# A change to a kernel

A Trainium2 kernel in raw Bass. Each change is traced through the code before it is run; then its result is given, and at the end why.

## The inputs

From the reference program:

~~~python
kernel_name = 'mk_macaron_d1_jaxref_r8_01b902'
~~~

The reference program's inputs, by name, type and shape:

~~~text
L0_attn_x: float32 [1, 1024, 256]
L0_attn_ln1_g: float32 [256]
L0_attn_ln1_b: float32 [256]
L0_attn_ln2_g: float32 [256]
L0_attn_ln2_b: float32 [256]
L0_attn_tm_g: float32 [256]
L0_attn_tm_b: float32 [256]
L0_attn_time_decay: float32 [256]
L0_attn_time_first: float32 [256]
L0_attn_Wk: float32 [256, 256]
L0_attn_Wv: float32 [256, 256]
L0_attn_Wr: float32 [256, 256]
L0_attn_Wo: float32 [256, 256]
L0_attn_bo: float32 [256]
L0_attn_cm_g: float32 [256]
L0_attn_cm_b: float32 [256]
L0_attn_Wck: float32 [256, 1024]
L0_attn_Wcv: float32 [1024, 256]
L0_attn_Wcr: float32 [256, 256]
L0_ffn_norm1_w: float32 [256]
L0_ffn_norm2_w: float32 [256]
L0_ffn_wq: float32 [256, 2048]
L0_ffn_wk: float32 [256, 512]
L0_ffn_wv: float32 [256, 512]
L0_ffn_wo: float32 [2048, 256]
L0_ffn_gate_w: float32 [256, 8]
L0_ffn_w1: float32 [8, 256, 512]
L0_ffn_w3: float32 [8, 256, 512]
L0_ffn_w2: float32 [8, 512, 256]
~~~

## The kernel

This version passes the check below. Parts that the changes do not touch are left out, as marked.

~~~python
from contextlib import ExitStack
import numpy as np
import concourse.bass as bass
from concourse import mybir
F32 = mybir.dt.float32
F32R = mybir.dt.float32r
BF16 = mybir.dt.bfloat16
I32 = mybir.dt.int32
U32 = mybir.dt.uint32
ALU = mybir.AluOpType
ACT = mybir.ActivationFunctionType
AX = mybir.AxisListType
P = 128
T, D = 1024, 256
NT, DC = T // P, D // P
HEADS, KVH, HD = 16, 4, 128
REP = HEADS // KVH
E, F = 8, 512
FC = F // P
TOPK = 2
NS = (TOPK * T + E * (P - 1)) // P
RI = 1024
IC = RI // P
HALF = 512
SCALE = float(1.0 / np.sqrt(HD))
EPS, EPS_RWKV = 1e-5, 1e-12
BIG = 1e30
THETA = 1000000.0
RES = 2
TURNS = NT * (NT + 1) // 2
SOFT = NT * REP
def turns_before(i):
    return i * (i + 1) // 2
def group_order(more):
    steps = {}
    def add(engine, step, us, place, *before):
        steps[step] = (engine, us, place, [x for x in before if x in steps])
# ... lines 38 to 65 left out
        before = [(what, *blocks[n - 1][:2]) for what in ("project", "crossed", "straight", "rotated")] if n else [None] * 4
# ... lines 67 to 89 left out
        for step, (engine, us, at, before) in steps.items():
# ... lines 91 to 103 left out
        engine, us, _, _ = steps[step]
# ... lines 105 to 109 left out
SLACK = {"PE": 0.1, "ACT": 0.1, "DVE": 0.1, "Pool": 0.1}
def slot_users(order):
    found, n, last = {}, 0, [None, None]
    for step in order["PE"]:
        if step[0] in ("scores", "project"):
            found[step] = (n % 2, n // 2, last[n % 2])
            last[n % 2] = step
            n += 1
    return found, n // 2
_first = [("k", 0), ("q0", 0), ("q0", 1), ("q0", 2), ("q0", 3), ("k", 1)]
def staggered(*lags):
    return [(what, *_first[n - lag]) for n in range(len(_first) + max(lag for _, lag in lags))
            for what, lag in lags if 0 <= n - lag < len(_first)]
FIRST = {
# ... lines 124 to 129 left out
C_KEY, C_THR, C_BEFORE, C_SLOT = 0, 8, 72, 136
C_ALL = C_SLOT + NS * E
def constants():
# ... lines 133 to 136 left out
    ident = np.eye(P, dtype=np.float32)
    r = np.arange(P)
    mask = np.where(r[None, :] <= r[:, None], 0.0, -BIG).astype(np.float32)
    before = (r[:, None] < r[None, :]).astype(np.float32)
# ... lines 141 to 143 left out
    small[:, C_THR:C_THR + E * E] = np.tile(P * e, E)
    small[:, C_BEFORE:C_BEFORE + E * E] = (e[None, :] < e[:, None]).ravel()
    small[:, C_SLOT:] = np.repeat(np.arange(NS), E)
    left = np.tile((T - 1 - np.arange(T, dtype=np.float32))[None, :], (P, 1))
# ... lines 148 to 153 left out
def macaron(nc, a, out, scratch):
    xs_dram, ys_dram, xsave_dram = scratch
    with ExitStack() as ctx:
        def sb(name, shape, dt=F32, c=ctx):
            return c.enter_context(nc.sbuf_tensor(name, shape, dt))
        def sem(name):
            return ctx.enter_context(nc.semaphore(name))
        ps = ctx.enter_context(nc.psum_tensor("ps", [P, 8, 512], F32))
        h = sb("h", [P, NT, D])
        rope = sb("rope", [P, 2, T])
        probs = sb("probs", [P, 2, REP, T])
        flat = probs[:].rearrange("p a b t -> p (a b t)")
        x = flat[:, 0:NT * D].rearrange("p (t d) -> p t d", t=NT)
        y = flat[:, NT * D:2 * NT * D].rearrange("p (t d) -> p t d", t=NT)
        back = flat[:, 2 * NT * D:].rearrange("p (k t d) -> p k t d", k=2, t=NT)
        kT = flat[:, 2 * NT * D:].rearrange("p (i t) -> p i t", i=IC)
        zeros = flat[:, 2 * NT * D:].rearrange("p (n d) -> p n d", d=D)
        square = sb("square", [P, 3, P])
        ident, upper = square[:, 0, :], square[:, 2, :]
        square16 = sb("square16", [P, 2, P], BF16)
        ones = sb("ones", [P, P])
        small = sb("small", [P, C_ALL])
        cols = sb("cols", [P, 2, 8])
        gate = sb("gate", [P, DC, E])
        stats = sb("stats", [P, NT, 6])
        meanvar = sb("meanvar", [P, NT, 2])
        mean = sb("mean", [P, NT])
        var = sb("var", [P, 2, NT])
        std = sb("std", [P, 2, NT])
# ... lines 183 to 188 left out
            w_in = sb("w_in", [P, DC, REP * HD + 2 * HD], c=phase)
# ... lines 190 to 200 left out
        with ExitStack() as phase:
            experts = sb("experts", [P, E, 3 * DC * F], c=phase)
# ... lines 203 to 206 left out
            xs = sb("xs", [P, 2, D], c=phase)
            xsT = sb("xsT", [P, 2, DC, P], c=phase)
            gated = sb("gated", [P, 2, F], c=phase)
            hid = sb("hid", [P, 2, F], c=phase)
            hidT = sb("hidT", [P, 2, FC, P], c=phase)
            ys = sb("ys", [P, 2, D], c=phase)
            logits = sb("logits", [P, NT, E], c=phase)
            work = sb("work", [P, NT, E], c=phase)
            pick = sb("pick", [P, 2, NT, E], c=phase)
            both = sb("both", [P, NT, E], c=phase)
            top = sb("top", [P, 2, NT], c=phase)
            key = sb("key", [P, NT], c=phase)
            wts = sb("wts", [P, 2, NT], c=phase)
            count = sb("count", [P, E], c=phase)
            cube = sb("cube", [P, NS, E], c=phase)
            tiles = sb("tiles", [P, E], c=phase)
            first = sb("first", [P, E], c=phase)
            slotf = sb("slotf", [P, 2, NT], c=phase)
            slot = sb("slot", [P, 2, NT], U32, c=phase)
# ... lines 226 to 246 left out
        leftv = flat[:, NT * D:NT * D + T]
        N1, N2, TMG, TMB, CMG, CMB, TF, TD = range(8)
        S = {}
        for name in (
            "square_in consts_in experts_in x_in cols_in zeros_set zeros_out qkv_in wo_in rwkv_in left_in saved x_back stored "
            "h_ready owner_ready dve_step consts_ready var_ready std_ready y_ready turned xT_ready "
            "w_split wo_split projected_qk projected_v cross_ready straight_ready rotated qk_ready v_high v_low "
            "sines_in qk_sum qk_high "
            "tokT_high tokT_low scores_ready max_ready exp_done rowinv_ready pool_step "
            "turn_done probsT_high probsT_low pv_done attnT_high attnT_low out_ps out_added xT_clear "
            "logits_ps routing_ps routed pick_ready scattered gap_ready gap_exp "
            "xs_turned xsT_ready up_done silu_done hid_ready hid_turned hidT_ready down_done ys_ready "
            "mix_ready v_done decay_done decay_used vw_ready u_done u_ready r_done r_ready r_used ck_done ck_relu ck_sq "
            "cv_done cv_sig cv_used x_final"
        ).split():
            S[name] = sem(name)
        xs_in = [sem("xs_in_even"), sem("xs_in_odd")]
        ys_out = [sem("ys_out_even"), sem("ys_out_odd")]
        gathered = [sem(f"gathered_{t}") for t in range(NT)]
        PAR = [(NS + 1) // 2, NS // 2]
# ... lines 267 to 275 left out
        def chunks(name):
            return a[name].rearrange("(c p) n -> p c n", p=P)
        def column(name):
            return a[name].rearrange("(c p) -> p c", p=P)
        def softmax_n(gg, i, hd):
            return gg * SOFT + i * REP + hd
        ORDERS = {more: group_order(more)[0] for more in (True, False)}
        TURN_OF = [0, 4]
        class Group:
            def __init__(self, f, g, order):
                self.gg = f * KVH + g
                self.users, _ = slot_users(order)
                self.first = first = order is FIRST
                self.qk0 = 10 * KVH * f + (0 if first else 6 + 10 * g)
                self.qk = {}
                for step in order["PE"]:
                    if step[0] == "project" and step[1] != "v":
                        self.qk[step[1:]] = len(self.qk)
                self.v0 = 2 * (KVH * f + (0 if first else g + 1))
            def slot(self, step):
                return self.users[step][0]
            def terms(self, block):
                n = self.qk[block]
                if self.first:
                    return straight4[:, n % 4, :], crossed4[:, n % 4, :]
                return straight[:, n % 2, :], crossed[:, n % 2, :]
            def qk_n(self, block):
                return self.qk0 + self.qk[block]
        def qk_place(what, k):
            if what == "k":
                return REP * HD, k, keysT[:, :, k * HALF:(k + 1) * HALF]
            half = int(what[1])
            return k * HD, half, queriesT[:, :, k, half * HALF:(half + 1) * HALF]
        block = ctx.enter_context(nc.Block())
        @block.sync
        def _(sp):
            sp.dma_start(x, x_dram).then_inc(S["x_in"], 16)
            sp.dma_start(square[:], a["c_square"].rearrange("p (k n) -> p k n", k=3)).then_inc(S["square_in"], 16)
            def load_constants():
                for n, name in enumerate(("L0_ffn_norm1_w", "L0_ffn_norm2_w", "L0_attn_tm_g", "L0_attn_tm_b",
                                          "L0_attn_cm_g", "L0_attn_cm_b", "L0_attn_time_first", "L0_attn_time_decay")):
                    with nc.allow_non_contiguous_dma(reason="256 single features"):
                        sp.dma_start(cols[:, :, n], column(name)).then_inc(S["cols_in"], 16)
                sp.dma_start(rope[:], a["c_rope"].rearrange("p (k t) -> p k t", k=2)).then_inc(S["consts_in"], 16)
                sp.dma_start(small[:], a["c_small"]).then_inc(S["consts_in"], 16)
                sp.dma_start(gate[:], chunks("L0_ffn_gate_w")).then_inc(S["consts_in"], 16)
            def load_expert(e):
                sp.dma_start(w1[:, e], a["L0_ffn_w1"][e].rearrange("(c p) n -> p c n", p=P)).then_inc(S["experts_in"], 16)
                sp.dma_start(w3[:, e], a["L0_ffn_w3"][e].rearrange("(c p) n -> p c n", p=P)).then_inc(S["experts_in"], 16)
                sp.dma_start(w2[:, e], a["L0_ffn_w2"][e].rearrange("(c p) n -> p c n", p=P)).then_inc(S["experts_in"], 16)
            def attention_weights(f):
                def load(g, first=False):
                    gg = f * KVH + g
                    sp.dma_start(w_in[:, :, 0:REP * HD], wq_d[:, :, bass.ds(g, 1), :]).then_inc(S["qkv_in"], 16)
                    sp.dma_start(w_in[:, :, REP * HD:REP * HD + HD], wk_d[:, :, bass.ds(g, 1), :]).then_inc(S["qkv_in"], 16)
                    sp.dma_start(w_in[:, :, REP * HD + HD:], wv_d[:, :, bass.ds(g, 1), :]).then_inc(S["qkv_in"], 16)
                    if first:
                        load_constants()
                    sp.dma_start(wo_in[:], wo_d[:, bass.ds(g, 1), :, :]).then_inc(S["wo_in"], 16)
# ... lines 335 to 338 left out
                with sp.Fori(1, KVH) as g:
                    sp.wait_ge(S["w_split"], 2 * (f * KVH + g))
                    sp.wait_ge(S["wo_split"], 2 * (f * KVH + g))
                    load(g)
            def load_xs(f, k, par, n):
                sp.dma_start(xs[:, par, :], xs_tiles[:, bass.ds(2 * k + par, 1), :]).then_inc(xs_in[par], 16)
            def store_ys(f, k, par):
                sp.wait_ge(S["ys_ready"], NS * f + 2 * k + par + 1)
                sp.dma_start(ys_tiles[:, bass.ds(2 * k + par, 1), :], ys[:, par, :]).then_inc(ys_out[par], 16)
            def moe(f):
                sp.wait_ge(S["out_ps"], 2 * NT * KVH * (f + 1))
                for e in range(RES, E):
                    load_expert(e)
                sp.dma_start(x, x_dram if f == 0 else xsave).then_inc(S["x_back"], 16)
                if f == 0:
                    for tile, src in ((Wv, "L0_attn_Wv"), (Wr, "L0_attn_Wr"), (Wo, "L0_attn_Wo"),
                                      (Wck, "L0_attn_Wck"), (Wcv, "L0_attn_Wcv"), (Wcr, "L0_attn_Wcr")):
                        sp.dma_start(tile[:], chunks(src)).then_inc(S["rwkv_in"], 16)
                    for n, name in enumerate(("ln1_g", "ln1_b", "ln2_g", "ln2_b", "bo")):
                        sp.dma_start(rows[:, n, :], a["L0_attn_" + name].rearrange("(a d) -> a d", a=1)
                                     .broadcast_to([P, D])).then_inc(S["rwkv_in"], 16)
                sp.wait_ge(S["scattered"], 16 * 16 * (f + 1))
                for par in range(2):
                    load_xs(f, 0, par, 0)
                with sp.Fori(0, (NS - 3) // 2) as k:
                    for par in range(2):
                        sp.wait_ge(S["xs_turned"], NS * f + 2 * k + par + 1)
                        load_xs(f, k + 1, par, 0)
                        store_ys(f, k, par)
                k = (NS - 3) // 2
                sp.wait_ge(S["xs_turned"], NS * f + 2 * k + 1)
                load_xs(f, k + 1, 0, 0)
                store_ys(f, k, 0)
                store_ys(f, k, 1)
                store_ys(f, k + 1, 0)
            attention_weights(0)
            moe(0)
            sp.wait_ge(S["turned"], 3 * NT)
            sp.dma_start(leftv, a["c_left"]).then_inc(S["left_in"], 16)
            sp.wait_ge(S["x_final"], 1)
# ... lines 379 to 388 left out
        def _(pool):
# ... lines 390 to 394 left out
            pool.dma_start(xs_tiles[:, 16:NS, :], zeros[:, 0:NS - 16, :]).then_inc(S["zeros_out"], 16)
            pool.wait_ge(S["consts_ready"], 1)
            pool.wait_ge(S["consts_in"], 16 * 3)
            def split(g_n, dst, src, arrived, need, signal):
                pool.wait_ge(S[arrived], need * (g_n + 1))
                one = ones[:, 0:1].rearrange("p (a b) -> p a b", a=1).broadcast_to([P, src.shape[1], src.shape[2]])
                pool.tensor_tensor(dst[:, 0], src, one, ALU.mult).then_inc(S[signal], 1)
                pool.wait_ge(S[signal], 2 * g_n + 1)
                pool.tensor_tensor(dst[:, 1], src, dst[:, 0].bitcast(F32), ALU.subtract).then_inc(S[signal], 1)
            def group(f, g, order):
                grp = Group(f, g, order)
                for what, i, k in order["Pool"]:
# ... lines 407 to 437 left out
            def attention(f):
                pool.wait_ge(S["w_split"], 2 * KVH * f + 1)
                pool.tensor_tensor(w_qkv[:, 1], w_in[:], w_qkv[:, 0].bitcast(F32), ALU.subtract).then_inc(S["w_split"], 1)
                group(f, 0, FIRST)
                split(f * KVH, w_o, wo_in[:], "wo_in", 16, "wo_split")
                with pool.Fori(0, KVH - 1) as g:
                    group(f, g, ORDERS[True])
                group(f, KVH - 1, ORDERS[False])
            def moe(f):
                pool.wait_ge(S["routed"], f + 1)
                if f == 0:
                    pool.wait_ge(S["zeros_out"], 32)
                for t in range(NT):
                    for k in range(TOPK):
                        pool.indirect_dma_start(
                            out=xs_dram, out_offset=bass.IndirectOffsetOnAxis(ap=slot[:, k, t:t + 1], axis=0),
                            in_=y[:, t, :], in_offset=None).then_inc(S["scattered"], 16)
                for par in range(2):
                    pool.wait_ge(ys_out[par], 16 * (f + 1) * PAR[par])
                for t in range(NT):
                    for k in range(TOPK):
                        pool.indirect_dma_start(
                            out=back[:, k, t, :], out_offset=None, in_=ys_dram,
                            in_offset=bass.IndirectOffsetOnAxis(ap=slot[:, k, t:t + 1], axis=0)
                        ).then_inc(gathered[t], 16)
# ... lines 463 to 469 left out
            def sqrt(k=1):
                n_std[0] += 1
                act.wait_ge(S["var_ready"], n_std[0])
                act.activation(std[:, 0:k, :], var[:, 0:k, :], ACT.Sqrt).then_inc(S["std_ready"], 1)
# ... lines 474 to 513 left out
            def attention(f):
                act.wait_ge(S["qkv_in"], 48 * (KVH * f + 1))
                act.activation(w_qkv[:, 0], w_in[:], ACT.Copy).then_inc(S["w_split"], 1)
                for t in range(NT):
                    act.wait_ge(S["h_ready"], NT * f + t + 1)
                    act.activation(y[:, t, :], h[:, t, :], ACT.Copy, scale=rstd[:, 1, t:t + 1]).then_inc(S["y_ready"], 1)
                if f == 0:
                    act.wait_ge(S["cols_in"], 16 * 8)
                for t in range(NT):
                    act.wait_ge(S["turned"], NT * TURN_OF[f] + t + 1)
                    for c in range(DC):
                        last = act.activation(tokT[:, 0, c, t * P:(t + 1) * P], ps[:, 4 + t % 4, c * P:(c + 1) * P],
                                              ACT.Copy, scale=cols[:, c, N1:N1 + 1])
                    last.then_inc(S["tokT_high"], 1)
                group(f, 0, FIRST)
                if f == 0:
                    act.wait_ge(S["zeros_out"], 32)
                with act.Fori(0, KVH - 1) as g:
                    group(f, g, ORDERS[True])
                group(f, KVH - 1, ORDERS[False])
            def expert_tile(f, tau, par, turn, silu):
                n = NS * f + tau
                if turn:
                    act.wait_ge(S["hid_turned"], n)
                    act.activation(hidT[:, 1 - par].rearrange("p c n -> p (c n)"), ps[:, 6, :], ACT.Copy
                                   ).then_inc(S["hidT_ready"], 1)
                if silu:
                    act.wait_ge(S["up_done"], n + 1)
                    act.activation(gated[:, par, :], ps[:, 2 * par, :], ACT.Silu).then_inc(S["silu_done"], 1)
            def moe(f):
                sqrt()
                act.wait_ge(S["gap_ready"], f + 1)
                act.activation(key[:], key[:], ACT.Exp).then_inc(S["gap_exp"], 1)
                expert_tile(f, 0, 0, False, True)
                with act.Fori(0, (NS - 3) // 2) as k:
                    expert_tile(f, 2 * k + 1, 1, True, True)
                    expert_tile(f, 2 * k + 2, 0, True, True)
                expert_tile(f, NS - 2, 1, True, True)
                expert_tile(f, NS - 1, 0, True, True)
                expert_tile(f, NS, 1, True, False)
# ... lines 554 to 589 left out
        def _(dve):
            steps = [0]
            def link(ins):
                steps[0] += 1
                ins.then_inc(S["dve_step"], 1)
                dve.wait_ge(S["dve_step"], steps[0])
            n_std = [0]
            n_turn = [0]
            def rstds(k=1):
                n_std[0] += 1
                dve.wait_ge(S["std_ready"], n_std[0])
                link(dve.reciprocal(rstd[:, 0:k, :], std[:, 0:k, :]))
            def moments(src):
                for t in range(NT):
                    last = dve.bn_stats(stats[:, t, :], src[:, t, :])
                link(last)
                for t in range(NT):
                    last = dve.bn_aggr(meanvar[:, t, :], stats[:, t, :])
                link(last)
            def normalise(dst, src, row=0, signal=False):
                for t in range(NT):
                    last = dve.tensor_scalar(dst[:, t, :], src[:, t, :], meanvar[:, t, 0:1], rstd[:, row, t:t + 1],
                                             ALU.subtract, ALU.mult)
                    if signal:
                        last.then_inc(S["y_ready"], 1)
                if not signal:
                    link(last)
            def scale_rows(dst, src, row, signal):
                for t in range(NT):
                    last = dve.tensor_scalar(dst[:, t, :], src[:, t, :], rstd[:, row, t:t + 1], None, ALU.mult)
                    if signal:
                        last.then_inc(S["y_ready"], 1)
                if not signal:
                    link(last)
            def two_norms(eps1, eps2):
                link(dve.tensor_scalar(var[:, 0, :], meanvar[:, :, 1], eps1, None, ALU.add))
                link(dve.reciprocal(std[:, 0, :], var[:, 0, :]))
                link(dve.tensor_tensor(var[:, 1, :], meanvar[:, :, 1], std[:, 0, :], ALU.mult))
                dve.tensor_scalar(var[:, 1, :], var[:, 1, :], eps2, None, ALU.add).then_inc(S["var_ready"], 1)
                rstds(2)
            def one_norm(eps):
                dve.tensor_scalar(var[:, 0, :], meanvar[:, :, 1], eps, None, ALU.add).then_inc(S["var_ready"], 1)
                rstds()
            def take_turned(gain, bias=None):
                u0 = NT * n_turn[0]
                n_turn[0] += 1
                for t in range(NT):
                    dve.wait_ge(S["turned"], u0 + t + 1)
                    src = ps[:, 4 + t % 4, 0:D].rearrange("p (c n) -> p c n", c=DC)
                    for c in range(DC):
                        dst = xT[:, c, 1 + t * P:1 + (t + 1) * P]
                        g = cols[:, c, gain:gain + 1]
                        if bias is None:
                            last = dve.tensor_scalar(dst, src[:, c, :], g, None, ALU.mult)
                        else:
                            last = dve.tensor_scalar(dst, src[:, c, :], g, cols[:, c, bias:bias + 1], ALU.mult, ALU.add)
                    last.then_inc(S["xT_ready"], 1)
            dve.memset(ones[:], 1.0)
            dve.wait_ge(S["square_in"], 16)
            dve.tensor_copy(square16[:], square[:, 0:2, :]).then_inc(S["consts_ready"], 1)
            dve.wait_ge(S["x_in"], 16)
            def attention(f):
                moments(x)
                two_norms(EPS, EPS)
                for t in range(NT):
                    dve.tensor_scalar(h[:, t, :], x[:, t, :], meanvar[:, t, 0:1], rstd[:, 0, t:t + 1],
                                      ALU.subtract, ALU.mult).then_inc(S["h_ready"], 1)
                if f == 0:
                    dve.wait_ge(S["cols_in"], 16 * 8)
                    dve.wait_ge(S["consts_in"], 16 * 3)
                u0 = NT * n_turn[0]
                n_turn[0] += 1
                for t in range(NT):
                    dve.wait_ge(S["tokT_high"], NT * f + t + 1)
                    for c in range(DC):
                        place = slice(t * P, (t + 1) * P)
                        last = dve.scalar_tensor_tensor(
                            out=tokT[:, 1, c, place], in0=ps[:, 4 + t % 4, c * P:(c + 1) * P], scalar=cols[:, c, N1:N1 + 1],
                            in1=tokT[:, 0, c, place].bitcast(F32), op0=ALU.mult, op1=ALU.subtract)
                    last.then_inc(S["xT_ready"], 1)
                group(f, 0, FIRST)
                with dve.Fori(0, KVH - 1) as g:
                    group(f, g, ORDERS[True])
                group(f, KVH - 1, ORDERS[False])
                dve.wait_ge(S["out_added"], REP * NT * KVH * (f + 1))
            def group(f, g, order):
                grp = Group(f, g, order)
                gg = grp.gg
                for what, i, k in order["DVE"]:
# ... lines 679 to 705 left out
                    if what == "max":
                        s, w, m = 2 * grp.slot(("scores", i, k)), (i + 1) * P, (i % 2) * REP + k
                        dve.wait_ge(S["scores_ready"], softmax_n(gg, i, k) + 1)
                        dve.tensor_reduce(negmax[:, m:m + 1], ps[:, s:s + 2, :].rearrange("p b n -> p (b n)")[:, 0:w],
                                          AX.X, ALU.max, negate=True).then_inc(S["max_ready"], 1)
                    if what == "low":
                        m = turns_before(i) + k
                        dve.wait_ge(S["probsT_high"], TURNS * gg + m + 1)
                        dve.tensor_tensor(probsT[:, m % 3, 1, :], ps[:, 4 + m % 2, :], probsT[:, m % 3, 0, :].bitcast(F32),
                                          ALU.subtract).then_inc(S["probsT_low"], 1)
                    if what == "attn_low":
                        m = (i % 3) * REP
                        dve.wait_ge(S["attnT_high"], NT * gg + i + 1)
                        dve.tensor_tensor(attnT[:, i % 2, 1, :], ps[:, 6 + i % 2, :], attnT[:, i % 2, 0, :].bitcast(F32),
                                          ALU.subtract).then_inc(S["attnT_low"], 1)
                        dve.reciprocal(rowinv[:, m:m + REP], rowsum[:, m:m + REP]).then_inc(S["rowinv_ready"], 1)
                    if what == "added":
                        m = (i % 3) * REP
                        dve.wait_ge(S["rowinv_ready"], NT * gg + i + 1)
                        dve.wait_ge(S["out_ps"], 2 * (NT * gg + i) + k + 1)
                        for hd in (2 * k, 2 * k + 1):
                            if hd:
                                dve.wait_ge(S["out_added"], REP * (NT * gg + i) + hd)
                            dve.scalar_tensor_tensor(out=h[:, i, :], in0=ps[:, 6 + i % 2, (hd % 2) * D:(hd % 2 + 1) * D],
                                                     scalar=rowinv[:, m + hd:m + hd + 1], in1=h[:, i, :],
                                                     op0=ALU.mult, op1=ALU.add).then_inc(S["out_added"], 1)
            def route(f):
                bc = lambda ap: ap.rearrange("p (t o) -> p t o", o=1).broadcast_to([P, NT, E])
                keys = small[:, C_KEY:C_KEY + E].rearrange("p (o e) -> p o e", o=1).broadcast_to([P, NT, E])
                dve.wait_ge(S["logits_ps"], f + 1)
                link(dve.tensor_copy(logits[:], ps[:, 0, 0:NT * E].rearrange("p (t e) -> p t e", t=NT)))
                for k in range(TOPK):
                    src = logits if k == 0 else work
                    if k == 1:
                        link(dve.scalar_tensor_tensor(out=work[:], in0=pick[:, 0], scalar=-BIG, in1=logits[:],
                                                      op0=ALU.mult, op1=ALU.add))
                    link(dve.tensor_reduce(top[:, k, :], src[:], AX.X, ALU.max))
                    link(dve.tensor_tensor(pick[:, k], src[:], bc(top[:, k, :]), ALU.is_equal))
                    link(dve.tensor_tensor(pick[:, k], pick[:, k], keys, ALU.mult))
                    link(dve.tensor_reduce(key[:], pick[:, k], AX.X, ALU.max))
                    link(dve.tensor_tensor(pick[:, k], pick[:, k], bc(key[:]), ALU.is_equal))
                dve.tensor_tensor(both[:], pick[:, 0], pick[:, 1], ALU.add).then_inc(S["pick_ready"], 1)
                dve.tensor_tensor(key[:], top[:, 1, :], top[:, 0, :], ALU.subtract).then_inc(S["gap_ready"], 1)
                dve.wait_ge(S["gap_exp"], f + 1)
                link(dve.tensor_scalar(wts[:, 1, :], key[:], 1.0, None, ALU.add))
                link(dve.reciprocal(wts[:, 0, :], wts[:, 1, :]))
                link(dve.tensor_tensor(wts[:, 1, :], key[:], wts[:, 0, :], ALU.mult))
                dve.wait_ge(S["routing_ps"], f + 1)
                link(dve.tensor_copy(count[:], ps[:, 1, 128:128 + E]))
                sq = cube[:, 0:E, :]
                link(dve.tensor_tensor(sq, count[:].rearrange("p (e o) -> p e o", o=1).broadcast_to([P, E, E]),
                                       small[:, C_THR:C_THR + E * E].rearrange("p (e k) -> p e k", e=E), ALU.is_gt))
                link(dve.tensor_reduce(tiles[:], sq, AX.X, ALU.add))
                link(dve.tensor_tensor(sq, tiles[:].rearrange("p (o e) -> p o e", o=1).broadcast_to([P, E, E]),
                                       small[:, C_BEFORE:C_BEFORE + E * E].rearrange("p (e k) -> p e k", e=E), ALU.mult))
                link(dve.tensor_reduce(first[:], sq, AX.X, ALU.add))
                link(dve.tensor_scalar(count[:], first[:], float(P), None, ALU.mult))
                link(dve.tensor_tensor(work[:], ps[:, 1, 0:NT * E].rearrange("p (t e) -> p t e", t=NT),
                                       count[:].rearrange("p (o e) -> p o e", o=1).broadcast_to([P, NT, E]), ALU.add))
                for k in range(TOPK):
                    link(dve.tensor_tensor(pick[:, k], pick[:, k], work[:], ALU.mult))
                    link(dve.tensor_reduce(slotf[:, k, :], pick[:, k], AX.X, ALU.add))
                dve.tensor_copy(slot[:], slotf[:]).then_inc(S["routed"], 1)
                link(dve.tensor_tensor(tiles[:], tiles[:], first[:], ALU.add))
                link(dve.tensor_tensor(cube[:], small[:, C_SLOT:].rearrange("p (n e) -> p n e", n=NS),
                                       tiles[:].rearrange("p (o e) -> p o e", o=1).broadcast_to([P, NS, E]), ALU.is_ge))
                link(dve.tensor_reduce(ownerf[:], cube[:], AX.X, ALU.add))
                dve.tensor_scalar(owner[:], ownerf[:], float(E - 1), None, ALU.min).then_inc(S["owner_ready"], 1)
            def take_xs(f, tau, par):
                n = NS * f + tau
                dve.wait_ge(S["xs_turned"], n + 1)
                for c in range(DC):
                    last = dve.tensor_scalar(xsT[:, par, c, :], ps[:, 4 + par, c * P:(c + 1) * P],
                                             cols[:, c, N2:N2 + 1], None, ALU.mult)
                last.then_inc(S["xsT_ready"], 1)
            def take_hid(f, tau, par):
                dve.wait_ge(S["silu_done"], NS * f + tau + 1)
                dve.tensor_tensor(hid[:, par, :], gated[:, par, :], ps[:, 2 * par + 1, :], ALU.mult).then_inc(S["hid_ready"], 1)
            def take_ys(f, tau, par, k):
                dve.wait_ge(S["down_done"], NS * f + tau + 1)
                if not (isinstance(k, int) and PAR[par] * f + k == 0):
                    dve.wait_ge(ys_out[par], 16 * (PAR[par] * f + k))
                dve.tensor_copy(ys[:, par, :], ps[:, 7, 0:D]).then_inc(S["ys_ready"], 1)
            def moe(f):
                dve.memset(xT[:, :, 0:1], 0.0).then_inc(S["xT_clear"], 1)
                for t in range(NT):
                    last = dve.scalar_tensor_tensor(out=y[:, t, :], in0=h[:, t, :], scalar=1.0 / D, in1=h[:, t, :],
                                                    op0=ALU.mult, op1=ALU.mult, accum_out=var[:, 1, t:t + 1])
                link(last)
                dve.tensor_scalar(var[:, 0, :], var[:, 1, :], EPS, None, ALU.add).then_inc(S["var_ready"], 1)
                rstds()
                scale_rows(y, h, 0, True)
                take_turned(N2)
                route(f)
                take_xs(f, 0, 0)
                take_hid(f, 0, 0)
                take_xs(f, 1, 1)
                take_hid(f, 1, 1)
                take_xs(f, 2, 0)
                take_ys(f, 0, 0, 0)
                take_hid(f, 2, 0)
                take_xs(f, 3, 1)
                take_ys(f, 1, 1, 0)
                with dve.Fori(1, (NS - 3) // 2) as k:
                    take_hid(f, 2 * k + 1, 1)
                    take_xs(f, 2 * k + 2, 0)
                    take_ys(f, 2 * k, 0, k)
                    take_hid(f, 2 * k + 2, 0)
                    take_xs(f, 2 * k + 3, 1)
                    take_ys(f, 2 * k + 1, 1, k)
                k = (NS - 3) // 2
                take_hid(f, 2 * k + 1, 1)
                take_xs(f, 2 * k + 2, 0)
                take_ys(f, 2 * k, 0, k)
                take_hid(f, 2 * k + 2, 0)
                take_ys(f, 2 * k + 1, 1, k)
                take_ys(f, 2 * k + 2, 0, k + 1)
                dve.wait_ge(S["x_back"], 16 * (f + 1))
                for t in range(NT):
                    dve.wait_ge(gathered[t], 32 * (f + 1))
                    for k in range(TOPK):
                        link(dve.scalar_tensor_tensor(out=h[:, t, :], in0=back[:, k, t, :], scalar=wts[:, k, t:t + 1],
                                                      in1=h[:, t, :], op0=ALU.mult, op1=ALU.add))
                    last = dve.scalar_tensor_tensor(out=x[:, t, :], in0=h[:, t, :], scalar=0.5, in1=x[:, t, :],
                                                    op0=ALU.mult, op1=ALU.add)
                if f == 0:
                    link(last)
                else:
                    last.then_inc(S["x_final"], 1)
            def gain_rows(dst, k):
                for j, op in ((0, ALU.mult), (1, ALU.add)):
                    row = rows[:, k + j, :].rearrange("p (o d) -> p o d", o=1).broadcast_to([P, NT, D])
                    link(dve.tensor_tensor(dst, dst, row, op))
            def rwkv():
# ... lines 840 to 854 left out
                for n in range(4):
                    dve.wait_ge(S["v_done"], n + 1)
                    dve.wait_ge(S["decay_done"], n + 1)
                    dve.tensor_tensor_reduce(out=decay[:], in0=ps[:, n, :], in1=decay[:], scale=1.0, scalar=0.0,
                                             op0=ALU.mult, op1=ALU.add, accum_out=vsum[:, n:n + 1]).then_inc(S["decay_used"], 1)
                dve.wait_ge(S["decay_used"], 4)
                dve.wait_ge(S["mix_ready"], 2)
                link(dve.tensor_reduce(vmix[:], vsum[:].rearrange("p (c k) -> p c k", c=2), AX.X, ALU.add))
                for c in range(DC):
                    dve.tensor_scalar(vwide[:, c, :], ones[:], vmix[:, c:c + 1], None, ALU.mult).then_inc(S["vw_ready"], 1)
                dve.wait_ge(S["u_done"], 1)
                link(dve.tensor_tensor(u[:], ps[:, 0, 0:D], rows[:, 4, :], ALU.add))
# ... lines 867 to 895 left out
            attention(0)
            moe(0)
            rwkv()
            attention(1)
            moe(1)
        @block.tensor
        def _(pe):
            n_turn = [0]
            pe.wait_ge(S["consts_ready"], 1)
            def turn_tokens():
                u0 = NT * n_turn[0]
                n_turn[0] += 1
                for t in range(NT):
                    pe.wait_ge(S["y_ready"], u0 + t + 1)
                    if t >= 4:
                        pe.wait_ge(S["xT_ready"], u0 + t - 3)
                    for c in range(DC):
                        last = pe.transpose(ps[:, 4 + t % 4, c * P:(c + 1) * P], y[:, t, c * P:(c + 1) * P], ident)
                    last.then_inc(S["turned"], 1)
            def tokens(c, t):
                return xT[:, c, 1 + t * P:1 + (t + 1) * P]
            def attention(f):
                turn_tokens()
                pe.wait_ge(S["xT_ready"], NT * n_turn[0])
                group(f, 0, FIRST)
                with pe.Fori(0, KVH - 1) as g:
                    group(f, g, ORDERS[True])
                group(f, KVH - 1, ORDERS[False])
            def products(dst, lhsT, rhs, start, stop):
                pe.matmul(dst, lhsT[0], rhs[0], start=start, stop=False)
                pe.matmul(dst, lhsT[1], rhs[0], start=False, stop=False)
                return pe.matmul(dst, lhsT[0], rhs[1], start=False, stop=stop)
            def parts(tensor, *index):
                return [tensor[(slice(None), part) + index] for part in range(2)]
            def group(f, g, order):
                grp = Group(f, g, order)
                gg = grp.gg
                every = slice(None)
                for step in order["PE"]:
# ... lines 935 to 946 left out
                    if what == "project" and i == "v":
                        if k == 0:
                            pe.wait_ge(S["w_split"], 2 * (gg + (2 if order is not FIRST else 1)))
                        for t in range(4 * k, 4 * k + 4):
                            dst = ps[:, 2 * s, (t % 4) * HD:(t % 4 + 1) * HD]
# ... lines 952 to 955 left out
                    elif what == "project":
                        pe.wait_ge(S["w_split"], 2 * (gg + (1 if i == "q1" or order is FIRST else 2)))
                        col, half, _ = qk_place(i, k)
                        for c in range(DC):
# ... lines 960 to 976 left out
                    if what == "turn":
# ... lines 978 to 982 left out
                        for hd in range(REP):
                            last = pe.transpose(ps[:, 4 + m % 2, hd * P:(hd + 1) * P],
                                                probs[:, i % 2, hd, k * P:(k + 1) * P], ident)
                        last.then_inc(S["turn_done"], 1)
                    if what == "values":
                        m = turns_before(i) + k
                        pe.wait_ge(S["probsT_low"], TURNS * gg + m + 1)
                        if k == 0:
                            if i >= 2:
                                pe.wait_ge(S["out_added"], REP * (NT * gg + i - 1))
                        last = products(ps[:, 6 + i % 2, :], parts(values, k, every), [probsT[:, m % 3, 0], probsT[:, m % 3, 1]],
                                        k == 0, k == i)
                        if k == i:
                            last.then_inc(S["pv_done"], 1)
                    if what == "out":
                        if k == 0:
                            if i == 0:
                                pe.wait_ge(S["wo_split"], 2 * (gg + 1))
                            pe.wait_ge(S["attnT_low"], NT * gg + i + 1)
                        else:
                            pe.wait_ge(S["out_added"], REP * (NT * gg + i) + 2)
                        for hd in (2 * k, 2 * k + 1):
                            last = products(ps[:, 6 + i % 2, (hd % 2) * D:(hd % 2 + 1) * D],
                                            [attnT[:, i % 2, part, hd * P:(hd + 1) * P] for part in range(2)],
                                            parts(w_o, hd, every), True, True)
                        last.then_inc(S["out_ps"], 1)
            def expert(tau):
                return pe.value_load(owner[0:1, bass.ds(tau, 1)], min_val=0, max_val=E - 1)
            def turn_xs(f, tau, par, k):
                pe.wait_ge(xs_in[par], 16 * (PAR[par] * f + k + 1))
                for c in range(DC):
                    last = pe.transpose(ps[:, 4 + par, c * P:(c + 1) * P], xs[:, par, c * P:(c + 1) * P], ident)
                last.then_inc(S["xs_turned"], 1)
            def up(f, tau, par):
                e = expert(tau)
                pe.wait_ge(S["xsT_ready"], NS * f + tau + 1)
                for w, b in ((w1, 2 * par), (w3, 2 * par + 1)):
                    for c in range(DC):
                        last = pe.matmul(ps[:, b, :], xsT[:, par, c, :], w[:, bass.ds(e, 1), c, :],
                                         start=(c == 0), stop=(c == DC - 1))
                last.then_inc(S["up_done"], 1)
            def turn_hid(f, tau, par):
                pe.wait_ge(S["hid_ready"], NS * f + tau + 1)
                for c in range(FC):
                    last = pe.transpose(ps[:, 6, c * P:(c + 1) * P], hid[:, par, c * P:(c + 1) * P], ident)
                last.then_inc(S["hid_turned"], 1)
            def down(f, tau, par):
                e = expert(tau)
                pe.wait_ge(S["hidT_ready"], NS * f + tau + 1)
                if not (isinstance(tau, int) and NS * f + tau == 0):
                    pe.wait_ge(S["ys_ready"], NS * f + tau)
                for c in range(FC):
                    last = pe.matmul(ps[:, 7, 0:D], hidT[:, par, c, :], w2[:, bass.ds(e, 1), c, :],
                                     start=(c == 0), stop=(c == FC - 1))
                last.then_inc(S["down_done"], 1)
            def moe(f):
                turn_tokens()
                pe.wait_ge(S["xT_ready"], NT * n_turn[0])
                for t in range(NT):
                    for c in range(DC):
                        last = pe.matmul(ps[:, 0, t * E:(t + 1) * E], tokens(c, t), gate[:, c, :],
                                         start=(c == 0), stop=(c == DC - 1))
                last.then_inc(S["logits_ps"], 1)
                pe.wait_ge(S["pick_ready"], f + 1)
                pe.matmul(ps[:, 1, 0:NT * E], upper, both[:].rearrange("p t e -> p (t e)"), start=True, stop=False)
                for s in range(1, NT):
                    pe.matmul(ps[:, 1, s * E:NT * E], ones[:], both[:, 0:NT - s, :].rearrange("p t e -> p (t e)"),
                              start=False, stop=(s == NT - 1))
                for t in range(NT):
                    last = pe.matmul(ps[:, 1, 128:128 + E], ones[:], both[:, t, :], start=(t == 0), stop=(t == NT - 1))
                last.then_inc(S["routing_ps"], 1)
                pe.wait_ge(S["owner_ready"], f + 1)
                pe.wait_ge(S["experts_in"], 16 * 3 * (RES + (E - RES) * (f + 1)))
                turn_xs(f, 0, 0, 0)
                up(f, 0, 0)
                turn_xs(f, 1, 1, 0)
                def step(tau, par, k, more=True):
                    turn_hid(f, tau - 1, 1 - par)
                    up(f, tau, par)
                    if more:
                        turn_xs(f, tau + 1, 1 - par, k)
                    down(f, tau - 1, 1 - par)
                with pe.Fori(0, (NS - 3) // 2) as k:
                    step(2 * k + 1, 1, k + 1)
                    step(2 * k + 2, 0, k + 1)
                k = (NS - 3) // 2
                step(NS - 2, 1, k + 1)
                step(NS - 1, 0, k + 1, more=False)
                turn_hid(f, NS - 1, 0)
                down(f, NS - 1, 0)
            def rwkv():
                turn_tokens()
                pe.wait_ge(S["xT_ready"], NT * n_turn[0])
                for n in range(4):
                    hc, th = divmod(n, 2)
# ... lines 1078 to 1096 left out
                turn_tokens()
                pe.wait_ge(S["xT_ready"], NT * n_turn[0])
                for th in range(2):
                    for ic in range(IC):
# ... lines 1101 to 1123 left out
_INS = ["L0_attn_x", "L0_attn_ln1_g", "L0_attn_ln1_b", "L0_attn_ln2_g", "L0_attn_ln2_b", "L0_attn_tm_g",
# ... lines 1125 to 1128 left out
def kernel(**inputs):
# ... lines 1130 to 1135 left out
    for name, value in given.items():
        v = np.ascontiguousarray(value)
        arrays[f"in_{name}_dram"] = v
        args[name] = nc.dram_tensor(f"in_{name}_dram", v.shape, mybir.dt.from_np(v.dtype), kind="ExternalInput").ap()
    out = nc.dram_tensor("out_dram", (1, T, D), F32, kind="ExternalOutput").ap()
    scratch = (nc.dram_tensor("xs_dram", (NS * P, D), F32, kind="Internal").ap(),
               nc.dram_tensor("ys_dram", (NS * P, D), F32, kind="Internal").ap(),
               nc.dram_tensor("xsave_dram", (T, D), F32, kind="Internal").ap())
# ... lines 1144 to 1147 left out
~~~

## The check

Each version is built for the chip and then run in the instruction-level simulator with its race detector on. The run must end, and the outputs must be finite and agree with the reference within bounds. A version can fail by a data race, a semaphore race, a deadlock, NaN or inf, wrong values, a read of memory that it has not written, or a refusal by the build. The simulator fills memory that was never written with NaN and refuses most reads of bytes that still belong to an earlier tile.

## Change 1, to the kernel above

~~~diff
--- before.py
+++ after.py
@@ -169,8 +169,9 @@
         kT = flat[:, 2 * NT * D:].rearrange("p (i t) -> p i t", i=IC)
         zeros = flat[:, 2 * NT * D:].rearrange("p (n d) -> p n d", d=D)
         square = sb("square", [P, 3, P])
-        ident, upper = square[:, 0, :], square[:, 2, :]
-        square16 = sb("square16", [P, 2, P], BF16)
+        ident = square[:, 0, :]
+        square16 = sb("square16", [P, 3, P], BF16)
+        ones16 = sb("ones16", [P, P], BF16)
         ones = sb("ones", [P, P])
         small = sb("small", [P, C_ALL])
         cols = sb("cols", [P, 2, 8])
@@ -213,7 +214,7 @@
             logits = sb("logits", [P, NT, E], c=phase)
             work = sb("work", [P, NT, E], c=phase)
             pick = sb("pick", [P, 2, NT, E], c=phase)
-            both = sb("both", [P, NT, E], c=phase)
+            both = sb("both", [P, NT, E], BF16, c=phase)
             top = sb("top", [P, 2, NT], c=phase)
             key = sb("key", [P, NT], c=phase)
             wts = sb("wts", [P, 2, NT], c=phase)
@@ -253,7 +254,7 @@
             "w_split wo_split projected_qk projected_v cross_ready straight_ready rotated qk_ready v_high v_low "
             "sines_in qk_sum qk_high "
             "tokT_high tokT_low scores_ready max_ready exp_done rowinv_ready pool_step "
-            "turn_done probsT_high probsT_low pv_done attnT_high attnT_low out_ps out_added xT_clear "
+            "turn_done probsT_high probsT_low pv_done attnT_high attnT_low squared out_ps out_added xT_clear "
             "logits_ps routing_ps routed pick_ready scattered gap_ready gap_exp "
             "xs_turned xsT_ready up_done silu_done hid_ready hid_turned hidT_ready down_done ys_ready "
             "mix_ready v_done decay_done decay_used vw_ready u_done u_ready r_done r_ready r_used ck_done ck_relu ck_sq "
@@ -347,9 +348,18 @@
                 sp.dma_start(ys_tiles[:, bass.ds(2 * k + par, 1), :], ys[:, par, :]).then_inc(ys_out[par], 16)
             def moe(f):
                 sp.wait_ge(S["out_ps"], 2 * NT * KVH * (f + 1))
+                sp.wait_ge(S["squared"], NT * (f + 1))
                 for e in range(RES, E):
                     load_expert(e)
+                sp.wait_ge(S["scattered"], 16 * 16 * (f + 1))
+                for par in range(2):
+                    load_xs(f, 0, par, 0)
                 sp.dma_start(x, x_dram if f == 0 else xsave).then_inc(S["x_back"], 16)
+                with sp.Fori(0, (NS - 3) // 2) as k:
+                    for par in range(2):
+                        sp.wait_ge(S["xs_turned"], NS * f + 2 * k + par + 1)
+                        load_xs(f, k + 1, par, 0)
+                        store_ys(f, k, par)
                 if f == 0:
                     for tile, src in ((Wv, "L0_attn_Wv"), (Wr, "L0_attn_Wr"), (Wo, "L0_attn_Wo"),
                                       (Wck, "L0_attn_Wck"), (Wcv, "L0_attn_Wcv"), (Wcr, "L0_attn_Wcr")):
@@ -357,14 +367,6 @@
                     for n, name in enumerate(("ln1_g", "ln1_b", "ln2_g", "ln2_b", "bo")):
                         sp.dma_start(rows[:, n, :], a["L0_attn_" + name].rearrange("(a d) -> a d", a=1)
                                      .broadcast_to([P, D])).then_inc(S["rwkv_in"], 16)
-                sp.wait_ge(S["scattered"], 16 * 16 * (f + 1))
-                for par in range(2):
-                    load_xs(f, 0, par, 0)
-                with sp.Fori(0, (NS - 3) // 2) as k:
-                    for par in range(2):
-                        sp.wait_ge(S["xs_turned"], NS * f + 2 * k + par + 1)
-                        load_xs(f, k + 1, par, 0)
-                        store_ys(f, k, par)
                 k = (NS - 3) // 2
                 sp.wait_ge(S["xs_turned"], NS * f + 2 * k + 1)
                 load_xs(f, k + 1, 0, 0)
@@ -645,8 +647,9 @@
                             last = dve.tensor_scalar(dst, src[:, c, :], g, cols[:, c, bias:bias + 1], ALU.mult, ALU.add)
                     last.then_inc(S["xT_ready"], 1)
             dve.memset(ones[:], 1.0)
+            dve.memset(ones16[:], 1.0)
             dve.wait_ge(S["square_in"], 16)
-            dve.tensor_copy(square16[:], square[:, 0:2, :]).then_inc(S["consts_ready"], 1)
+            dve.tensor_copy(square16[:], square[:]).then_inc(S["consts_ready"], 1)
             dve.wait_ge(S["x_in"], 16)
             def attention(f):
                 moments(x)
@@ -729,6 +732,11 @@
                             dve.scalar_tensor_tensor(out=h[:, i, :], in0=ps[:, 6 + i % 2, (hd % 2) * D:(hd % 2 + 1) * D],
                                                      scalar=rowinv[:, m + hd:m + hd + 1], in1=h[:, i, :],
                                                      op0=ALU.mult, op1=ALU.add).then_inc(S["out_added"], 1)
+                        if k == 1 and order is ORDERS[False]:
+                            dve.wait_ge(S["out_added"], REP * (NT * gg + i + 1))
+                            dve.scalar_tensor_tensor(out=w_in[:, 0, 0:D], in0=h[:, i, :], scalar=1.0 / D, in1=h[:, i, :],
+                                                     op0=ALU.mult, op1=ALU.mult, accum_out=var[:, 1, i:i + 1]
+                                                     ).then_inc(S["squared"], 1)
             def route(f):
                 bc = lambda ap: ap.rearrange("p (t o) -> p t o", o=1).broadcast_to([P, NT, E])
                 keys = small[:, C_KEY:C_KEY + E].rearrange("p (o e) -> p o e", o=1).broadcast_to([P, NT, E])
@@ -788,10 +796,7 @@
                 dve.tensor_copy(ys[:, par, :], ps[:, 7, 0:D]).then_inc(S["ys_ready"], 1)
             def moe(f):
                 dve.memset(xT[:, :, 0:1], 0.0).then_inc(S["xT_clear"], 1)
-                for t in range(NT):
-                    last = dve.scalar_tensor_tensor(out=y[:, t, :], in0=h[:, t, :], scalar=1.0 / D, in1=h[:, t, :],
-                                                    op0=ALU.mult, op1=ALU.mult, accum_out=var[:, 1, t:t + 1])
-                link(last)
+                dve.wait_ge(S["squared"], NT * (f + 1))
                 dve.tensor_scalar(var[:, 0, :], var[:, 1, :], EPS, None, ALU.add).then_inc(S["var_ready"], 1)
                 rstds()
                 scale_rows(y, h, 0, True)
@@ -902,16 +907,18 @@
         def _(pe):
             n_turn = [0]
             pe.wait_ge(S["consts_ready"], 1)
+            def turn_token(t):
+                u0 = NT * n_turn[0]
+                pe.wait_ge(S["y_ready"], u0 + t + 1)
+                if t >= 4:
+                    pe.wait_ge(S["xT_ready"], u0 + t - 3)
+                for c in range(DC):
+                    last = pe.transpose(ps[:, 4 + t % 4, c * P:(c + 1) * P], y[:, t, c * P:(c + 1) * P], ident)
+                last.then_inc(S["turned"], 1)
             def turn_tokens():
-                u0 = NT * n_turn[0]
+                for t in range(NT):
+                    turn_token(t)
                 n_turn[0] += 1
-                for t in range(NT):
-                    pe.wait_ge(S["y_ready"], u0 + t + 1)
-                    if t >= 4:
-                        pe.wait_ge(S["xT_ready"], u0 + t - 3)
-                    for c in range(DC):
-                        last = pe.transpose(ps[:, 4 + t % 4, c * P:(c + 1) * P], y[:, t, c * P:(c + 1) * P], ident)
-                    last.then_inc(S["turned"], 1)
             def tokens(c, t):
                 return xT[:, c, 1 + t * P:1 + (t + 1) * P]
             def attention(f):
@@ -1036,20 +1043,26 @@
                                      start=(c == 0), stop=(c == FC - 1))
                 last.then_inc(S["down_done"], 1)
             def moe(f):
-                turn_tokens()
-                pe.wait_ge(S["xT_ready"], NT * n_turn[0])
-                for t in range(NT):
+                def gate_logits(t):
+                    pe.wait_ge(S["xT_ready"], NT * n_turn[0] + t + 1)
                     for c in range(DC):
                         last = pe.matmul(ps[:, 0, t * E:(t + 1) * E], tokens(c, t), gate[:, c, :],
                                          start=(c == 0), stop=(c == DC - 1))
-                last.then_inc(S["logits_ps"], 1)
+                    if t == NT - 1:
+                        last.then_inc(S["logits_ps"], 1)
+                for t in range(NT):
+                    turn_token(t)
+                    if t:
+                        gate_logits(t - 1)
+                gate_logits(NT - 1)
+                n_turn[0] += 1
                 pe.wait_ge(S["pick_ready"], f + 1)
-                pe.matmul(ps[:, 1, 0:NT * E], upper, both[:].rearrange("p t e -> p (t e)"), start=True, stop=False)
+                pe.matmul(ps[:, 1, 0:NT * E], square16[:, 2, :], both[:].rearrange("p t e -> p (t e)"), start=True, stop=False)
                 for s in range(1, NT):
-                    pe.matmul(ps[:, 1, s * E:NT * E], ones[:], both[:, 0:NT - s, :].rearrange("p t e -> p (t e)"),
+                    pe.matmul(ps[:, 1, s * E:NT * E], ones16[:], both[:, 0:NT - s, :].rearrange("p t e -> p (t e)"),
                               start=False, stop=(s == NT - 1))
                 for t in range(NT):
-                    last = pe.matmul(ps[:, 1, 128:128 + E], ones[:], both[:, t, :], start=(t == 0), stop=(t == NT - 1))
+                    last = pe.matmul(ps[:, 1, 128:128 + E], ones16[:], both[:, t, :], start=(t == 0), stop=(t == NT - 1))
                 last.then_inc(S["routing_ps"], 1)
                 pe.wait_ge(S["owner_ready"], f + 1)
                 pe.wait_ge(S["experts_in"], 16 * 3 * (RES + (E - RES) * (f + 1)))
~~~

### Trace

1. The diff, hunk by hunk.
- Tiles: `upper` is dropped, `square16` grows to [P,3,P] BF16, and `ones16` [P,P] BF16 is new.
- `both` becomes BF16, [P,8,8].
- A new semaphore `squared` appears.
- SP `moe`: adds `wait_ge(S["squared"], NT*(f+1))`. The `scattered` wait, the first `load_xs` pair and the Fori move up. The `x` load now sits after the first pair, and the `rwkv_in` loads sit after the Fori.
- DVE start: memset of `ones16`, and the copy of all three squares.
- DVE "added": in the last group, a square-and-sum of `h[:, i]` with scratch output `w_in[:, 0, 0:D]`, sum in `var[:, 1, i]`, increment of `squared`.
- DVE `moe`: the eight square-and-sum instructions and their link go, and a wait on `squared` comes.
- PE: `turn_token` is split out of `turn_tokens`, and the gate matmuls (bank 0) interleave with the turns (banks 4 to 7).
- PE routing matmuls (bank 1) take `square16[:, 2, :]`, `ones16` and BF16 `both`.

2. Who writes `ones16` and `square16[:, 2]` before PE reads them? DVE issues the `ones` memset, the `ones16` memset, then waits `square_in` >= 16, which covers the whole `square` DMA, and copies [P,3,P] to [P,3,P]. The copy increments `consts_ready`. PE begins with `pe.wait_ge(S["consts_ready"], 1)`. The Trainium skill (PSUM page) gives a strict FIFO on this engine, so the memset before the copy is complete as well. Indices 0 and 1 of `square16` keep their meaning. Any other use of `upper` would lie in unprinted lines, and none is printed.

3. Does BF16 lose routing values? `both` is the sum of two picks made by `is_equal`. The second pick works on `work`, where the first choice has -BIG added, so each sum is 0 or 1. `before` is 0 or 1 and `ones16` is 1. PSUM holds fp32, and the largest count is 1024. Everything is exact. Both operands of each matmul are BF16, so no dtype mix arises. The DVE writes BF16 to SBUF, where the narrow-write rule for PSUM does not apply. The add is a plain `tensor_tensor`, not a reduction. The only printed readers of `both` are the PE matmuls, all changed.

4. Accumulation bits in bank 1. The first matmul has start=True over columns 0:64. For s = 1 to 7, start=False covers columns 8s:64, already written, so they add. The count group at 128:136 then clears the bank's bits but not its data, and nothing adds to 0:64 afterwards.

5. The added square instruction. For f = 0 the last group has gg = 3. With i = 0, k = 1, the loop issues hd = 2 and 3, and `out_added` reaches 4*24+4 = 100. The new wait is REP*(24+0+1) = 100. For i = 4 it is 116, for i = 7 it is 128. Each asks for increments already issued by DVE itself, so it ends and it closes the read-after-write on `h[:, i]`. `order is ORDERS[False]` holds since the call passes that very object. FIRST and ORDERS[True] are other objects, so the loop body emits none. Eight increments per f: `squared` is 8, then 16 for f = 1. The waits NT*(f+1) are 8 and 16 and ask for all of them.

6. Is `w_in` still in use when DVE writes scratch there? Its readers are the ACT copy to `w_qkv[:, 0]` and the Pool subtraction for the first group, and the two instructions of Pool's `split` for the later groups, each incrementing `w_split`. The group-3 weights are split during group 2, where PE's projections of the next group wait `w_split` >= 2*(gg+2) = 8, meaning both parts of all four groups. DVE reaches "added" of group 3 only after `out_ps`, which PE raises after those projections. That orders both reads, and through `qkv_in` the DMA before them, ahead of the scratch write. The printed Fori on SP ends at g = 3, so no fourth load arrives. Part of `attention_weights` is left out; the f = 1 load is issued by SP after its `squared` wait of `moe(0)`.

7. Does `w_in` share bytes with the expert tiles? The phases suggest it. `load_expert(2..7)` now comes after `sp.wait_ge(S["squared"], NT*(f+1))`, so all eight scratch writes have landed. Experts 0 and 1 stay loaded, and attention tiles must already keep off them. The eight scratch writes to the same bytes are on one engine with nobody reading them, and before each later one DVE waits on `out_added` for adds issued after the scratch write before it. The write is in bounds: 256 of 768 columns.

8. Is `var[:, 1]` free during the group? `two_norms` wrote it, ACT's sqrt read it, and `rstds(2)` waited for `std_ready` before `h` was even made. In `moe`, DVE waits `squared` before `tensor_scalar(var[:, 0, :], var[:, 1, :], ...)`, replacing the removed link exactly. The sum uses the final `h`: four heads of the last group are added. `y` is no longer scribbled on; `scale_rows` writes it fully, after the end-of-attention wait `out_added` >= 128, which follows all probability turns.

9. PE counting in `moe(0)`. `n_turn` is 1, so u0 = 8. Trip 0: `y_ready` >= 9, turn. Trip 1: turn 1, then `gate_logits(0)` waits `xT_ready` >= 9. Trip 4: turn 4 waits `xT_ready` >= 9, then logits of 3 wait 12. After trip 7, `gate_logits(7)` waits 16 and increments `logits_ps`, then `n_turn` is 2. In attention, `turn_tokens` increments once after its loop, with the same u0 for all t. Could PE starve DVE? DVE's take of token t needs only turn t, issued before logits t; no cycle.

10. Bank conflicts. The gate matmuls write bank 0 while DVE reads banks 4 to 7: different banks. Earlier attention readers of bank 0 are ordered through the softmax chain, `out_added`, and then `y_ready`, waited before the first logits. Each t group opens with start=True and closes before the next. PE reads `xT` columns of token t-1 while DVE writes later columns: disjoint.

11. SP order. The scatter by Pool needs `routed` and `zeros_out`, neither behind the moved loads. The `x` load, now later, goes to flat 0:2048; the scatter reads `y` at 2048:4096 and `back` is higher. DVE waits `x_back` only at the end of `moe`, and by then SP has issued it before the Fori. In the Fori, trip 0 waits `xs_turned` >= 1 and `ys_ready` >= 1; the last trip, k = 9, waits 19, 20. NS = 23, and the tail still uses k = 10. `rwkv_in` is issued after the Fori and needed only in `rwkv`, so its later arrival holds up nothing in `moe`. For those tiles a later write only widens the gap after attention.

12. Space: 512 bytes more per partition in the base, 128 less in the phase. The total cannot be formed from the printed lines, and the growth is small.

13. Weighing: no fault was found. The riskiest new access is the scratch write into `w_in`, closed on one side by the `w_split` wait of PE and on the other by SP's wait on `squared`. The forecast is a pass, with remaining doubt in the unprinted uses of `upper` and in the space total.

Verdict before the run: it passes the check (chance of passing: 88 in 100).

### Result

The version passed the check.

## Why change 1 passed

A near version failed with a data race:

~~~text
RaceCondition: Single-core race (core 0)
WRITE(w_in) without proper synchronization with prior op WRITE(experts) that updates experts_in to 112, but this WRITE only waited on experts_in >= 96. The prior op is SDMA packets on HWDGE queue of SP (qSPDynamicHW) engines 0,1,2,3,4,5,6,7,8,9,10,11,12,13,14,15 (#35 on engine 0).
Prior Instruction I-103 :  SP DMACopy wait:S[out_ps]>=64 out=[dt.float32@experts_set+6144:[[24576, 128], [512, 2], [1, 512]]] in=[dt.float32@in_L0_ffn_w1_dram_set+262144:[[512, 128], [65536, 2], [1, 512]]] queue=qSPDynamicHW mode=Copy oob_is_err=True cce_op=AluOpType.bypass single_packet=False ant_dge_precooked=True  update:S[experts_in]+=16
[cut]
~~~

From that version to this one:

~~~diff
--- before.py
+++ after.py
@@ -349,4 +349,5 @@
             def moe(f):
                 sp.wait_ge(S["out_ps"], 2 * NT * KVH * (f + 1))
+                sp.wait_ge(S["squared"], NT * (f + 1))
                 for e in range(RES, E):
                     load_expert(e)
~~~

The new square-and-sum uses `out=w_in[:, 0, 0:D]` as scratch, and the message shows that `w_in` and `experts` share bytes. SP once needed only `sp.wait_ge(S["out_ps"], 2 * NT * KVH * (f + 1))`, 2*8*4 = 64 for f = 0. PE raises that count as its last `out` matmuls end, before DVE has added them and run the last squares. `sp.wait_ge(S["squared"], NT * (f + 1))` holds the loads until all eight scratch writes have completed.

The near version lacks exactly this line. Its message names the SP DMACopy I-103 with `wait:S[out_ps]>=64`, destination offset 6144. One expert is 3*2*512 = 3072 elements, so this is `w1[:, 2]`, the first load of `load_expert(2)`. It takes `experts_in` from 96 (two experts, six DMAs) to 112. The WRITE(w_in) had waited only for 96. The writer's instruction is not shown; it is likely the new `scalar_tensor_tensor`. Landing after the load, it would overwrite expert weights (not run).

The rule comes from the code and the message: two writers of aliased bytes need an order between them, here a semaphore, and `out_ps` says nothing about DVE's later writes.

On a chip. No chip run of this version is shown, and a pass in the simulator leaves that open.

The trace in hindsight. The forecast was right. Step 7 decided it: it suspected the shared bytes and closed them with the `squared` wait, which the near run confirms. Step 6 is false in "no fourth load arrives": `load` runs for g = 0, 1, 2, 3, so the fourth does arrive and no fifth does; its conclusion stands on the `w_split` wait of 8. Step 2 holds in "so the memset before the copy is complete as well": the Trainium skill's PSUM page gives a strict FIFO, and PE waits for `consts_ready`, which the later copy on the same engine increments; the simulator accepted the order. Steps 6, 7 and 12 leaned partly on left-out lines (`attention_weights`, the tile layout, the space total). The pass settles the doubts over `upper` and over space.

To carry over. When a change adds a scratch write into a tile that shares bytes with a later phase's DMA destination, check that the DMA's issuer waits for the scratch write itself and not only for an earlier matmul count.
